# Cost-weighted pairing of the two PE row halves, with transposes and projection lanes redistributed over the beats

A Trainium2 kernel in Tile, reviewed for correctness before it was run.

## The reference

~~~python
import numpy as np
import jax
import jax.numpy as jnp
def _softmax(x, axis=-1):
    return jax.nn.softmax(x, axis=axis)
def _gelu(x):
    return jax.nn.gelu(x, approximate=True)
def _silu(x):
    return jax.nn.silu(x)
def _sigmoid(x):
    return jax.nn.sigmoid(x)
def _layernorm(x, axis=-1, eps=1e-05):
    m = jnp.mean(x, axis=axis, keepdims=True)
    v = jnp.var(x, axis=axis, keepdims=True)
    return (x - m) / jnp.sqrt(v + eps)
def _scatter_add(tgt, idx, src, axis=0):
    return tgt.at[idx].add(src)
def _segment_sum(src, seg, n):
    return jax.ops.segment_sum(src, seg, n)
kernel_name = 'mk_pixart_seq_d1_seqx_r4_5fe24f'
def setup_inputs(seed: int=0):
    np.random.seed(seed)
    _w = jnp.asarray
    def _rec_inputs():
        import jax
        import jax.numpy as jnp
        _rk = jax.random.key(seed)
        x = -0.0002928 + 1 * jax.random.normal(jax.random.fold_in(_rk, 1), (16, 256, 256), jnp.float32)
        _lenS = 256 - jax.random.randint(jax.random.fold_in(_rk, 7), (16,), 0, max(1, 256 // 4) + 1, jnp.int32)
        _lenS2 = 256 - jax.random.randint(jax.random.fold_in(_rk, 8), (16,), 0, max(1, 256 // 4) + 1, jnp.int32)
        cond_1024 = 0.0061147 + 1.02565 * jax.random.normal(jax.random.fold_in(_rk, 11), (16, 256), jnp.float32)
        _ctx_1024P = jax.random.normal(jax.random.fold_in(_rk, 12), (16, 16, 256), jnp.float32)
        _ctx_1024c = jax.random.dirichlet(jax.random.fold_in(_rk, 512), 0.3 * jnp.ones((16,), jnp.float32), (16, 256))
        _ctx_1024t = jnp.einsum('bsk,bkd->bsd', _ctx_1024c, _ctx_1024P)
        _ctx_1024t = _ctx_1024t * jax.lax.rsqrt(jnp.mean(jnp.square(_ctx_1024t)) + 1e-12) * 0.953939
        ctx_1024 = -0.00265004 + 0.998804 * (_ctx_1024t + 0.3 * jax.random.normal(jax.random.fold_in(_rk, 612), (16, 256, 256), jnp.float32))
        return (x, cond_1024, ctx_1024)
    x, cond_1024, ctx_1024 = _rec_inputs()
    def _L0_xcond_setup():
        import jax, jax.numpy as jnp
        import numpy as np
        LN_EPS = 1e-06
        def _ln(x):
            mu = jnp.mean(x, axis=-1, keepdims=True)
            var = jnp.var(x, axis=-1, keepdims=True)
            return (x - mu) * jax.lax.rsqrt(var + LN_EPS)
        key = jax.random.key(seed)
        H, NH = (256, 16)
        B, N, S = (4, 256, 77)
        MLP = int(H * 4.0)
        ks = jax.random.split(key, 20)
        s = 1.0 / np.sqrt(H)
        return {'x': jax.random.normal(ks[0], (B, N, H), jnp.float32), 'c': jax.random.normal(ks[1], (B, H), jnp.float32), 'context': jax.random.normal(ks[2], (B, S, H), jnp.float32), 'W_mod': jax.random.normal(ks[3], (H, 6 * H), jnp.float32) * s, 'b_mod': jnp.zeros((6 * H,), jnp.float32), 'W_qkv': jax.random.normal(ks[4], (H, 3 * H), jnp.float32) * s, 'b_qkv': jnp.zeros((3 * H,), jnp.float32), 'W_proj': jax.random.normal(ks[5], (H, H), jnp.float32) * s, 'b_proj': jnp.zeros((H,), jnp.float32), 'W_qc': jax.random.normal(ks[6], (H, H), jnp.float32) * s, 'b_qc': jnp.zeros((H,), jnp.float32), 'W_kvc': jax.random.normal(ks[7], (H, 2 * H), jnp.float32) * s, 'b_kvc': jnp.zeros((2 * H,), jnp.float32), 'W_cproj': jax.random.normal(ks[8], (H, H), jnp.float32) * s, 'b_cproj': jnp.zeros((H,), jnp.float32), 'W_mlp1': jax.random.normal(ks[9], (H, MLP), jnp.float32) * s, 'b_mlp1': jnp.zeros((MLP,), jnp.float32), 'W_mlp2': jax.random.normal(ks[10], (MLP, H), jnp.float32) * (1.0 / np.sqrt(MLP)), 'b_mlp2': jnp.zeros((H,), jnp.float32)}
    _L0_xcond_all = _L0_xcond_setup()
    _L0_xcond_in = {k: v for k, v in _L0_xcond_all.items() if k in ('W_mod', 'b_mod', 'W_qkv', 'b_qkv', 'W_proj', 'b_proj', 'W_qc', 'b_qc', 'W_kvc', 'b_kvc', 'W_cproj', 'b_cproj', 'W_mlp1', 'b_mlp1', 'W_mlp2', 'b_mlp2')}
    del _L0_xcond_all
    return {'x': x, 'cond_1024': cond_1024, 'ctx_1024': ctx_1024, 'L0_xcond_W_mod': _L0_xcond_in['W_mod'], 'L0_xcond_b_mod': _L0_xcond_in['b_mod'], 'L0_xcond_W_qkv': _L0_xcond_in['W_qkv'], 'L0_xcond_b_qkv': _L0_xcond_in['b_qkv'], 'L0_xcond_W_proj': _L0_xcond_in['W_proj'], 'L0_xcond_b_proj': _L0_xcond_in['b_proj'], 'L0_xcond_W_qc': _L0_xcond_in['W_qc'], 'L0_xcond_b_qc': _L0_xcond_in['b_qc'], 'L0_xcond_W_kvc': _L0_xcond_in['W_kvc'], 'L0_xcond_b_kvc': _L0_xcond_in['b_kvc'], 'L0_xcond_W_cproj': _L0_xcond_in['W_cproj'], 'L0_xcond_b_cproj': _L0_xcond_in['b_cproj'], 'L0_xcond_W_mlp1': _L0_xcond_in['W_mlp1'], 'L0_xcond_b_mlp1': _L0_xcond_in['b_mlp1'], 'L0_xcond_W_mlp2': _L0_xcond_in['W_mlp2'], 'L0_xcond_b_mlp2': _L0_xcond_in['b_mlp2']}
def reference(x, cond_1024, ctx_1024, L0_xcond_W_mod, L0_xcond_b_mod, L0_xcond_W_qkv, L0_xcond_b_qkv, L0_xcond_W_proj, L0_xcond_b_proj, L0_xcond_W_qc, L0_xcond_b_qc, L0_xcond_W_kvc, L0_xcond_b_kvc, L0_xcond_W_cproj, L0_xcond_b_cproj, L0_xcond_W_mlp1, L0_xcond_b_mlp1, L0_xcond_W_mlp2, L0_xcond_b_mlp2):
    import jax
    import jax.numpy as jnp
    def _L0_xcond_ref(x, c, context, W_mod, b_mod, W_qkv, b_qkv, W_proj, b_proj, W_qc, b_qc, W_kvc, b_kvc, W_cproj, b_cproj, W_mlp1, b_mlp1, W_mlp2, b_mlp2):
        import jax, jax.numpy as jnp
        import numpy as np
        LN_EPS = 1e-06
        def _ln(x):
            mu = jnp.mean(x, axis=-1, keepdims=True)
            var = jnp.var(x, axis=-1, keepdims=True)
            return (x - mu) * jax.lax.rsqrt(var + LN_EPS)
        B, N, H = x.shape
        NH = 16
        hd = H // NH
        scale = hd ** (-0.5)
        c_proj = jax.nn.silu(c) @ W_mod + b_mod
        shift_a, scale_a, gate_a, shift_m, scale_m, gate_m = jnp.split(c_proj, 6, axis=-1)
        def modulate(t, shift, sc):
            return t * (1 + sc[:, None]) + shift[:, None]
        x_norm = modulate(_ln(x), shift_a, scale_a)
        qkv = x_norm @ W_qkv + b_qkv
        q, k, v = jnp.split(qkv, 3, axis=-1)
        q = q.reshape(B, N, NH, hd).transpose(0, 2, 1, 3)
        k = k.reshape(B, N, NH, hd).transpose(0, 2, 1, 3)
        v = v.reshape(B, N, NH, hd).transpose(0, 2, 1, 3)
        attn_w = jax.nn.softmax(jnp.einsum('bhqd,bhkd->bhqk', q, k) * scale, axis=-1)
        attn_out = jnp.einsum('bhqk,bhkd->bhqd', attn_w, v)
        attn_out = attn_out.transpose(0, 2, 1, 3).reshape(B, N, H)
        attn_out = attn_out @ W_proj + b_proj
        x = x + gate_a[:, None] * attn_out
        S = context.shape[1]
        q_c = _ln(x) @ W_qc + b_qc
        kv_c = _ln(context) @ W_kvc + b_kvc
        k_c, v_c = jnp.split(kv_c, 2, axis=-1)
        q_c = q_c.reshape(B, N, NH, hd).transpose(0, 2, 1, 3)
        k_c = k_c.reshape(B, S, NH, hd).transpose(0, 2, 1, 3)
        v_c = v_c.reshape(B, S, NH, hd).transpose(0, 2, 1, 3)
        c_attn_w = jax.nn.softmax(jnp.einsum('bhqd,bhsd->bhqs', q_c, k_c) * scale, axis=-1)
        c_attn_out = jnp.einsum('bhqs,bhsd->bhqd', c_attn_w, v_c)
        c_attn_out = c_attn_out.transpose(0, 2, 1, 3).reshape(B, N, H)
        c_attn_out = c_attn_out @ W_cproj + b_cproj
        x = x + c_attn_out
        x_norm2 = modulate(_ln(x), shift_m, scale_m)
        h = jax.nn.gelu(x_norm2 @ W_mlp1 + b_mlp1)
        h = h @ W_mlp2 + b_mlp2
        x = x + gate_m[:, None] * h
        return x
    x = _L0_xcond_ref(x, cond_1024, ctx_1024, L0_xcond_W_mod, L0_xcond_b_mod, L0_xcond_W_qkv, L0_xcond_b_qkv, L0_xcond_W_proj, L0_xcond_b_proj, L0_xcond_W_qc, L0_xcond_b_qc, L0_xcond_W_kvc, L0_xcond_b_kvc, L0_xcond_W_cproj, L0_xcond_b_cproj, L0_xcond_W_mlp1, L0_xcond_b_mlp1, L0_xcond_W_mlp2, L0_xcond_b_mlp2)
    return x
_drawn_inputs = setup_inputs
def setup_inputs(seed=0):
    import zlib
    import numpy as np
    out = dict(_drawn_inputs(seed))
    spreads = {'L0_xcond_b_mod': (0.0, 0.1),
     'L0_xcond_b_qkv': (0.0, 0.1),
     'L0_xcond_b_proj': (0.0, 0.1),
     'L0_xcond_b_qc': (0.0, 0.571),
     'L0_xcond_b_kvc': (0.0, 0.1),
     'L0_xcond_b_cproj': (0.0, 0.1),
     'L0_xcond_b_mlp1': (0.0, 0.1),
     'L0_xcond_b_mlp2': (0.0, 0.1)}
    factors = {}
    for name, (base, spread) in spreads.items():
        noise = np.random.default_rng([zlib.crc32(name.encode()), seed]).standard_normal(out[name].shape)
        drawn = base * np.exp(spread * noise) if base else spread * noise
        out[name] = jnp.asarray(drawn.astype(out[name].dtype))
    for name, factor in factors.items():
        out[name] = (out[name] * factor).astype(out[name].dtype)
    return out
~~~

## The kernel before

This version passed the check below.

Parts that the change does not touch are left out, as marked.

~~~python
from collections import defaultdict
from itertools import chain, zip_longest
from contextlib import ExitStack
import concourse.bass as bass
import concourse.tile as tile
from concourse import mybir
from concourse.masks import make_identity
from concourse._compat import with_exitstack
F32 = mybir.dt.float32
F32R = mybir.dt.float32r
AF = mybir.ActivationFunctionType
ALU = mybir.AluOpType
AX = mybir.AxisListType
P = 128
EPS = 1e-6
@with_exitstack
def pixart_block(
    ctx: ExitStack,
    tc: tile.TileContext,
    x, cond, ctxt,
    W_mod, b_mod, W_qkv, W_proj, b_proj, W_qc, W_kvc,
    W_cproj, b_cproj, W_mlp1, W_mlp2, b_mlp2, bias_rows,
    out,
):
    nc = tc.nc
    B, N, H = x.shape
    NH = 16
    HD = H // NH
    SCALE = HD ** -0.5
    NT = N // P
    KC = H // P
    MLP = W_mlp1.shape[1]
    NF = MLP // P
# ... lines 34 to 42 left out
    E_ = {'M': ((-17, -12, -10, -1, 1), (0, 3, 4, 7, 9), (8, 11, 13, 15)), 'CUT': 8, 'LN': {'s': 'pool', 'c': 'pool', 'q': 'pool'}, 'ON': (1, 1, 1), 'L0': -16, 'L1': 1, 'S0': -7, 'A0': 0, 'T0': 1, 'H': (7, 11, 14, 15), 'S1': 5, 'A1': 7, 'L2': 9, 'T1': 9, 'S2': 32, 'AP': 23, 'DV': (0, 1), 'HP': (1, 0), 'BZ': {}, 'AV': {1: [(1, 2), (1, 3)], 9: [(0, 0), (0, 1)]}, 'AHEAD': (0, 0, 0, 0, 0, 2), 'W1P': [(-9, 1), (-8, 1), (-7, 1), (-6, 1), (-5, 1), (-5, 5), (-4, 1), (-4, 3), (-4, 5), (-3, 1), (-3, 3), (-3, 5), (-2, 1)], 'W2P': [(-4, 7), (-3, 0), (-3, 4), (-3, 6), (-3, 7), (-2, 2), (-2, 4), (-2, 6), (-1, 0), (-1, 1)], 'XP': 1, 'IL': 1, 'MF': 0, 'SH': 4, 'RAMP': 1, 'HA': 1, 'MP': 16, 'W': (7, 1, 0, 0), 'PRE': 'z0qp z0kp load rest ld2 one0 silu b12 brow L0a turn L0b b4 L0d scale T0t sc1 hik lok L1a T0h L1b T0l b4 shift hiq K0a L1d bk loq K0m K0h K0x0 K0x1 K0y0p K0y1p T1t K0l T1h K0l0 K0l1 bq T1l Q0a Q0m Q0h Q0x0 Q0y0p Q0x1 Q0y1p Q0l Q0l0 Q0l1 z1kp z1qp K1a K1b hiv lov Q1a Q1b K1x0 K1x1 K1y0 K1y1 K1l K1l0 K1l1 Q1x0 Q1x1 Q1y0 Q1y1 Q1l Q1l0 Q1l1 L2a L2b L2c V0a V0b bv b5 ld3', 'SL': {(-1, 0): 'V1a', (-1, 1): 'T2t T2h T2p vone z2kp z2qp', (-1, 2): 'V1b', (-1, 3): 'rest', (-1,4): 'M0 rest one1 ld4', (-1, 5): 'K2a L3a', (-1, 6): 'K2m L3b L3p L3c', (-1, 7): 'd3 one2 rest', (0, 0): 'd6 rest', (0, 1): 'rest', (0, 2): 'd3', (0, 4): 'rest', (1, 0): 'rest', (1, 2): 'rest', (1, 4): 'rest', (30, 0): 'd3', (30, 1): 'd2', (30, 2): 'd3', (30, 5): 'd3', (31, 1): 'd2'}}
    PE = InOrder(nc.tensor, True)
    ACT, DVE, POOL, SP = (InOrder(e, True) for e in (nc.scalar, nc.vector, nc.gpsimd, nc.sync))
    const = ctx.enter_context(tc.tile_pool(name="const", bufs=1))
    work = ctx.enter_context(tc.tile_pool(name="work", bufs=2))
    dram = ctx.enter_context(tc.tile_pool(name="dram", bufs=2, space=bass.MemoryType.DRAM))
    psum = ctx.enter_context(tc.tile_pool(name="psum", bufs=2, space=bass.MemoryType.PSUM))
    LONG, SHORT = "gen", "tr"
    ps_turn = [0]
    def ps_gen(name, tag=None):
        if tag is None and ps_turn[0] is not None:
            ps_turn[0] ^= 1
            tag = (SHORT, LONG)[ps_turn[0]]
        tag = tag or SHORT
        return psum.tile([P, 512], F32, tag=tag, name=name, bufs=2)
    wz = const.tile([P, P], F32, name="wz")
    DVE.memset(wz, 0.0)
    ident = const.tile([P, P], F32, name="ident")
    make_identity(nc, ident)
    mhalf = const.tile([P, 2], F32, name="mhalf")
    POOL.memset(mhalf, -0.5)
    big = [const.tile([P, 2, 8, N], F32R, name=f"big{i}") for i in range(3)]
    vts = [const.tile([P, NT, NH, 32], F32, name=f"v{i}") for i in range(3)]
    mxs = [const.tile([P, 160], F32, name=f"mx{i}") for i in range(3)]
    for t_ in mxs:
        POOL.memset(t_, 0.0)
    wself = const.tile([P, 16, H], F32R, name="wself")
    ones = const.tile([8, N], F32, name="ones")
    DVE.memset(ones, 1.0)
    BMOD, BQKV, BQC, BKVC, BM1 = 0, 12, 18, 20, 24
    ct_ = work.tile([B, 2, H], F32, tag="qkh", name="c_sb", bufs=3)
    c_sb, th = ct_[:, 0], ct_[:, 1]
    SP.dma_start(c_sb, cond)
    X = {}
    def tok(ap, b):
        return ap[b].rearrange("(t p) h -> p t h", p=P)
    def load_x(b):
        X[b] = work.tile([P, NT, H], F32, tag="x", name=f"x_{b}", bufs=5)
        SP.dma_start(X[b], tok(x, b))
    brow = const.tile([32, P], F32, name="brow")
    def stage(w_ap, c0, name, tag="pt", bufs=5, t=None, q=SP):
        if t is None:
            t = work.tile([P, KC, H], F32, tag=tag, name=name, bufs=bufs)
# ... lines 86 to 90 left out
    def wtile(name, c):
        return [const.tile([P, KC, c], F32R, name=f"{name}{s}") for s in ("h", "l")]
# ... lines 93 to 95 left out
    cpT = const.tile([P, 12, B], F32, name="cpT")
    bqkv = const.tile([P, 6, B], F32, name="bqkv")
    sc1 = const.tile([P, 2, 2, B], F32, name="sc1")
    bT = const.tile([P, 32], F32, name="bT")
    sT = const.tile([P, KC, B], F32, name="sT")
    cb = const.tile([P, H], F32, name="cb")
    gd = dram.tile([B, 4, H], F32, name="gd", bufs=1)
    cd = dram.tile([1, H], F32, name="cd", bufs=1)
    st = psum.tile([P, 2, 512], F32, tag="st", name="st", bufs=1)
    sp = psum.tile([P, 2, 512], F32, tag="s", name="s", bufs=1)
# ... lines 106 to 118 left out
    def cols_wide(dst, w, lhs, bias, name):
        row = work.tile([B, H], F32, tag="xg", name=f"row_{name}")
        pst = ps_gen(f"ps_{name}")
        for k in range(KC):
            PE.matmul(pst[:B, :H], lhs[:, k], w[:, k], start=(k == 0), stop=(k == KC - 1))
        ACT.copy(row, pst[:B, :H])
        yield
        pst = ps_gen(f"psc_{name}")
        for n in range(KC):
            PE.transpose(pst[:, n * B:(n + 1) * B], row[:, n * P:(n + 1) * P], ident[:B, :B])
# ... lines 129 to 133 left out
    ts = [work.tile([P, 2, KC, H], F32, tag="pt", name=f"wf{i}", bufs=5) for i in range(3)]
    wm0, wm1, wk, wq, wv = (ts[i // 2][:, i % 2] for i in range(5))
    dummy = const.tile([P, 2], F32, name="dummy")
    def f_load():
        X[0] = work.tile([P, NT, H], F32, tag="x", name="x_0", bufs=5)
# ... lines 139 to 155 left out
    def f_brow():
        pst = sp[:, 1, :32]
        PE.transpose(pst[:, :32], brow, ident[:32, :32])
        ACT.copy(bT, pst[:, :32])
# ... lines 160 to 173 left out
    def setup_rest():
        gb = work.tile([B, 2, 2, H], F32, tag="pt", name="gb", bufs=5)
        gA, bb = gb[:, 0], gb[:, 1]
        bc = const.tile([1, H], F32, name="bc")
# ... lines 178 to 181 left out
        wcp = stage(W_cproj, 0, "wcp_f", "x1", 5)
        yield
        pst = ps_gen("ps_ga")
        for k in range(KC):
            PE.matmul(pst[:B, :H], sT[:, k], wg[:, k], start=(k == 0), stop=(k == KC - 1))
        DVE.tensor_tensor(gA[:, 0], pst[:B, :H], bb[:, 0], ALU.add)
        yield
        pst = ps_gen("ps_pb")
        for k in range(KC):
            PE.matmul(pst[:B, :H], bqkv[:, 4 + k], wp[:, k], start=(k == 0), stop=(k == KC - 1))
        DVE.tensor_tensor(gA[:, 1], pst[:B, :H], bb[:, 1], ALU.add)
        DVE.tensor_tensor(gA[:, 1], gA[:, 1], gA[:, 0], ALU.mult)
        SP.dma_start(gd[:, 0:2], gA)
        yield
        pst = ps_gen("ps_cb")
        for k in range(KC):
            PE.matmul(pst[:1, :H], bT[:, BKVC + 2 + k:BKVC + 3 + k], wcp[:, k],
                      start=(k == 0), stop=(k == KC - 1))
        DVE.tensor_tensor(bc, pst[:1, :H], bc, ALU.add)
        SP.dma_start(cd, bc)
        yield
        wkc, wqc = stage(W_kvc, 0, "wkc_f", "g", 3), stage(W_qc, 0, "wqc_f", "c", 2)
        wvc = stage(W_kvc, H, "wvc_f", "x1", 5)
        yield
        split(Wp[0], Wp[1], wp)
        yield
        split(Wkc[0], Wkc[1], wkc)
        yield
        split(Wqc[0], Wqc[1], wqc)
        yield
        split(Wvc[0], Wvc[1], wvc)
        yield
        split(Wcp[0], Wcp[1], wcp)
    class Box:
        pass
    def layernorm(src, name):
        o = Box()
        def stats():
            o.st = work.tile([P, NT, 6], F32, tag="bnst", name=f"st_{name}")
            for t in range(NT):
                DVE.bn_stats(o.st[:, t], src()[:, t])
        def rstd(power=True):
            o.mv = work.tile([P, NT, 2], F32, tag="bnmv", name=f"mv_{name}")
            for t in range(NT):
                DVE.bn_aggr(o.mv[:, t], o.st[:, t])
            o.rs = work.tile([P, NT], F32, tag="rstd", name=f"rs_{name}")
            DVE.tensor_scalar(o.rs, o.mv[:, :, 1], EPS, None, ALU.add)
            if power:
                o.pow()
        def pow():
            POOL.tensor_tensor(o.rs, o.rs, mhalf, ALU.pow)
        def apply(eng=E_['LN'].get(name[0])):
            o.xn = work.tile([P, NT, H], F32, tag="xn", name=f"xn_{name}", bufs=3)
            if eng == "act":
                nb = work.tile([P, NT], F32, tag="nb", name=f"nb_{name}")
                DVE.scalar_tensor_tensor(nb, o.mv[:, :, 0], -1.0, o.rs, ALU.mult, ALU.mult)
            for t in range(NT):
                if eng == "act":
                    ACT.activation(o.xn[:, t], src()[:, t], AF.Identity, bias=nb[:, t:t + 1],
                                   scale=o.rs[:, t:t + 1])
                else:
                    (DVE if eng == "dve" else POOL).tensor_scalar(
                        o.xn[:, t], src()[:, t], o.mv[:, t, 0:1], o.rs[:, t:t + 1],
                        ALU.subtract, ALU.mult)
        o.steps, o.pow = [stats, rstd, apply], pow
        return o
    def whole(pieces, o):
        for i, p in enumerate(pieces):
            PE.transpose(o.ps[:, i * P:(i + 1) * P], p, ident)
    def after(name):
        gate = PE.nop()
        tc.add_manual_dep(gate.ins, name, mybir.DependencyInfo(
            mybir.DependencyClass.Sync, mybir.DependencyReason.DATA), reason="one bank, two halves of the array")
    def half_turns(pieces, o):
        done = []
        def half(h):
            rows = slice(64 * h, 64 * h + 64)
            for i, p in enumerate(pieces):
                if i == 0 and done:
                    after(done[0])
                ins = PE.transpose(o.ps[:, i * P + 64 * h:i * P + 64 * h + 64], p[rows], ident[rows, rows])
                if i == len(pieces) - 1:
                    done.append(ins.ins.name)
                yield
        return half(0), half(1)
    def transposed(src, name, scale=None, pool=False):
        o = Box()
        def pieces():
            o.ps = ps_gen(f"psT_{name}", SHORT)
            return [src()[:, t, f * P:(f + 1) * P] for f in range(KC) for t in range(NT)]
        def turn():
            whole(pieces(), o)
        def halves():
            return half_turns(pieces(), o)
        def evac():
            y = o.y = work.tile([P, KC, N], F32, tag="y", name=f"y_{name}", bufs=2)
            if scale is None:
                ACT.copy(y.rearrange("p k n -> p (k n)"), o.ps)
            else:
                for f in range(KC):
                    ACT.activation(y[:, f], o.ps[:, f * N:(f + 1) * N], AF.Identity, scale=scale[f])
        def cut():
            hi = work.tile([P, KC, N], F32R, tag="xTh", name=f"xTh_{name}", bufs=5)
            lo = work.tile([P, KC, N], F32R, tag="xTl", name=f"xTl_{name}", bufs=5)
            o.xT = (hi, lo)
            POOL.tensor_copy(hi, o.y)
            POOL.tensor_tensor(lo, o.y, hi, ALU.subtract)
        def high():
            hi = work.tile([P, KC, N], F32R, tag="xTh", name=f"xTh_{name}", bufs=5)
            lo = work.tile([P, KC, N], F32R, tag="xTl", name=f"xTl_{name}", bufs=5)
# ... lines 292 to 306 left out
        def low_pool():
            hi, lo = o.xT
            y = work.tile([P, KC, N], F32, tag="y", name=f"y_{name}", bufs=2)
# ... lines 310 to 317 left out
        o.turn, o.high, o.low = turn, high, low_pool if pool else low
        o.halves, o.evac, o.cut = halves, evac, cut
        return o
    def mm3(dst, W, f, xT):
# ... lines 322 to 331 left out
                PE.matmul(dst, a[:, k, t * P:(t + 1) * P], b[:, k],
                          start=(start and n == 0), stop=(stop and n == 3 * kn - 1))
                n += 1
    def lane(o, half):
        rows = slice(half * 64, half * 64 + 64)
        if half:
            after(o.seen)
        for low in (False, True):
            for f in range(2):
                for k in range(KC):
                    for a, b in (((1, 0),) if low else ((0, 0), (0, 1))):
                        xT, W = o.src.xT, o.W
                        x_, w_ = xT[a][rows, k], W[b][rows, k]
                        if o.tok:
                            x_ = x_[:, f * P:(f + 1) * P]
                        else:
                            w_ = w_[:, f * P:(f + 1) * P]
                        ins = PE.matmul(o.ps[:, f * N:(f + 1) * N], *((x_, w_) if o.tok else (w_, x_)),
                                        start=o.fresh, stop=(half == 1 and low and k == KC - 1),
                                        skip_group_check=True)
                        o.seen = ins.ins.name
                        o.fresh = False
                        yield
    def lane0(x):
        if x:
            x.ps, x.fresh = ps_gen(f"ps_{x.name}", LONG), True
        return lane(x, 0) if x else iter(())
    def lane1(y):
        return lane(y, 1) if y else iter(())
    def take(it, n):
        for _ in range(n):
            next(it, None)
            yield
    def beside(a, b):
        for _ in zip_longest(chain(*a), chain(*b)):
            pass
    def to_stack(W, src, bias, dst, which, name):
        o = Box()
        lo_row = (2, 1)[which]
        o.W, o.src, o.tok, o.name = W, src, False, name
        def first():
            o.ps = ps_gen(f"ps_{name}", LONG)
            mm3(o.ps[:, 0:N], W, 0, src.xT)
        def third():
            mm3(o.ps[:, N:], W, 1, src.xT)
        def second():
            third()
            high()
        def high():
            o.hi = work.tile([P, KC, N], F32R, tag="qkh", name=f"h_{name}", bufs=3)
            for f in range(KC):
                ACT.activation(o.hi[:, f], o.ps[:, f * N:(f + 1) * N], AF.Identity, bias=bias[f])
        def low():
            o.lo = work.tile([P, KC, N], F32R, tag="qkl", name=f"l_{name}", bufs=3)
            for f in range(KC):
                DVE.scalar_tensor_tensor(o.lo[:, f], o.ps[:, f * N:(f + 1) * N], bias[f], o.hi[:, f],
                                         ALU.add, ALU.subtract)
        def low_pool():
            o.lo = work.tile([P, KC, N], F32R, tag="qkl", name=f"l_{name}", bufs=3)
            y = work.tile([P, KC, N], F32, tag="A", name=f"y_{name}", bufs=1)
# ... lines 392 to 410 left out
    def to_v(W, src, vt, name):
        o = Box()
        o.W, o.src, o.tok, o.name = W, src, True, f"v_{name}"
        def first():
            o.ps = ps_gen(f"psv_{name}", SHORT)
            mm3_tok(o.ps[:, 0:H], src.xT, 0, W)
        def second():
            mm3_tok(o.ps[:, H:], src.xT, 1, W)
            keep()
        def keep():
            ACT.copy(vt[:, :, :, 0:HD], o.ps.rearrange("p (t h i) -> p t h i", t=NT, h=NH))
        o.steps = [first, second]
        o.keep = keep
        return o
    X1 = {}
    G = {}
    X2d = dram.tile([B, N, H], F32, name="x2d", bufs=1)
    def load(u):
        if u.kind == "s":
            load_x(u.b)
        else:
            u.ct = work.tile([P, NT, H], F32, tag="c", name=f"c_{u.b}")
# ... lines 433 to 435 left out
    def build_pre(u):
        b = u.b
        u.mx = mxs[u.n % 3]
        if u.kind == "s":
            ln = layernorm(lambda: X[b], f"s{b}")
            u.ln = [ln]
            T = transposed(lambda: ln.xn, f"s{b}", [sc1[:, 0, f, b:b + 1] for f in range(KC)])
# ... lines 443 to 446 left out
        else:
            lc = layernorm(lambda: u.ct, f"c{b}")
            lx = layernorm(lambda: X1[b], f"q{b}")
            u.ln = [lc, lx]
            Tc = transposed(lambda: lc.xn, f"c{b}", pool=True)
            Tx = transposed(lambda: lx.xn, f"q{b}", pool=True)
            u.T = [Tc, Tx]
            u.K = to_stack(Wkc, Tc, [bT[:, BKVC + f:BKVC + f + 1] for f in range(KC)], u.k, 1, f"kc{b}")
            u.Q = to_stack(Wqc, Tx, [bT[:, BQC + f:BQC + f + 1] for f in range(KC)], u.q, 0, f"qc{b}")
            u.V = to_v(Wvc, Tc, u.v, f"c{b}")
    def build_post(u):
        b, name = u.b, f"{u.kind}{u.b}"
        W = Wp if u.kind == "s" else Wcp
        o = Box()
        def begin():
            if u.kind == "c":
                return
            G[b] = work.tile([P, 2, H], F32, tag="g", name=f"g_{b}", bufs=3)
            SP.dma_start(G[b].rearrange("p a h -> p (a h)"),
                         gd[b, 0:2].rearrange("a h -> (a h)").partition_broadcast(P))
        def gate():
            if u.kind == "c":
                return
            o.xg = work.tile([P, NT, H], F32, tag="xg", name=f"xg_{b}")
            POOL.tensor_tensor(o.xg, X[b], bc_t(G[b][:, 1]), ALU.add)
        def pieces(hf):
            o.ps = ps_gen(f"psA{hf}_{name}", SHORT)
            return [u.oT[hf][:, r, t * P:(t + 1) * P] for t in range(NT) for r in range(2)]
        def turn(hf):
# ... lines 476 to 478 left out
        def norm(hf):
            if hf == 0:
                o.A = work.tile([P, NT, H], F32, tag="A", name=f"A_{name}", bufs=1)
            pv = o.ps.rearrange("p (x h c) -> p x h c", x=4, h=4)
            rc = work.tile([P, 4, 4, 1], F32, tag="rc", name=f"rc{hf}_{name}")
            DVE.reciprocal(rc, pv[:, :, :, HD:HD + 1])
            A = o.A.rearrange("p t (r f) -> p (t r) f", r=2)[:, :, 64 * hf:64 * hf + 64]
            DVE.tensor_tensor(A.rearrange("p x (h i) -> p x h i", h=4),
                              pv[:, :, :, 0:HD], rc.to_broadcast([P, 4, 4, HD]), ALU.mult)
        aT = transposed(lambda: o.A, f"a{name}", pool=True)
        def proj(half):
            if half == 0:
                o.ps = ps_gen(f"psP_{name}")
            for t in range(NT):
                for k in range(KC):
                    for a, b in (((1, 0),) if half else ((0, 0), (0, 1))):
                        PE.matmul(o.ps[:, t * H:(t + 1) * H], aT.xT[a][:, k, t * P:(t + 1) * P], W[b][:, k],
                                  start=(half == t == k == b == 0), stop=(half == 1 and t == NT - 1 and k == KC - 1),
                                  skip_group_check=True)
        def end():
            t1 = work.tile([P, NT, H], F32, tag="t1", name=f"t1_{name}")
            o.t1 = t1
            ACT.copy(t1.rearrange("p t h -> p (t h)"), o.ps)
        def add():
            t1 = o.t1
            if u.kind == "s":
                POOL.tensor_tensor(t1, t1, bc_t(G[b][:, 0]), ALU.mult)
                X1[b] = work.tile([P, NT, H], F32, tag="x1", name=f"x1_{b}", bufs=5)
# ... lines 507 to 510 left out
        def store():
            if u.kind == "c":
                SP.dma_start(tok(X2d, b), o.out)
        o.W, o.src, o.tok, o.name = W, aT, True, f"P_{name}"
        o.aT, o.begin, o.gate, o.turn, o.norm, o.proj, o.end, o.add, o.store = aT, begin, gate, turn, norm, proj, end, add, store
        u.post, o.halves = o, halves
        o.hurry = u.kind == "s" and b in (0, B - 1)
    def heads(g):
        return [(par, 2 * g + j) for j in range(2) for par in range(2)]
    turn_of_s = [0]
    def s_tile(u, g, par, t, bank=None, home=sp):
        alone = bank is None
        if alone:
            turn_of_s[0] ^= 1
            bank = turn_of_s[0]
        apart = isinstance(home, tuple)
        for j in range(2):
            PE.matmul((home[bank] if apart else home[:, bank])[:, j * N:(j + 1) * N],
                      u.q[par * 64:par * 64 + 63, 2 * g + j, t * P:(t + 1) * P],
                      u.k[par * 64:par * 64 + 63, 2 * g + j, :], start=True, stop=True)
            if j == 0:
                yield
        mx = u.mx[:, 128 * (g // 2):128 * (g // 2) + 16].rearrange("p (r a t) -> p r a t", r=2, a=4)
        a = slice(2 * (g % 2), 2 * (g % 2) + 2)
        if alone or apart:
            src = home[bank] if apart else sp[:, bank]
            DVE.tensor_reduce(mx[:, par, a, t], src.rearrange("p (j n) -> p j n", j=2),
                              AX.X, ALU.max)
        elif bank == 1:
            DVE.tensor_reduce(mx[:, :, a, t], home.rearrange("p r (j n) -> p r j n", j=2),
                              AX.X, ALU.max)
        yield
    def m_part(u, hf):
        u.pm = ps_gen(f"psm_{u.n}_{hf}", SHORT)
        PE.transpose(u.pm[:, :P], u.mx[:, 32 * hf:32 * hf + P], ident)
        m_send(u, hf)
    def m_halves(u, hf):
        o = Box()
        o.ps = u.pm = ps_gen(f"psm_{u.n}_{hf}", SHORT)
        return half_turns([u.mx[:, 32 * hf:32 * hf + P]], o)
    def m_send(u, hf):
        m = work.tile([P, P], F32R, tag="m", name=f"m_{u.n}_{hf}", bufs=1)
        at = 96 * hf
        ACT.mul(m[at:at + 16], u.pm[at:at + 16, :P], -1.0)
        for par in range(2):
            SP.dma_start(u.q[par * 64 + 63:par * 64 + 64, 4 * hf:4 * hf + 4, :].bitcast(F32),
                         m[at + par * 8:at + (par + 1) * 8].bitcast(F32))
    def t_part(u, pair, par, st):
        for c in range(NT):
# ... lines 560 to 562 left out
            if c == 0:
                yield
        yield
    def exp(u, pair, st):
        u.pt[pair] = work.tile([P, 2, NT, N], F32, tag="pt", name=f"pt_{u.n}_{pair}", bufs=5)
# ... lines 568 to 574 left out
    def in_turn(*pieces):
        for _ in range(2):
            for f in pieces:
                next(f)
    def av_part(u, g):
        if g % 2 == 0:
            u.po = ps_gen(f"o_{u.n}_{g}", SHORT).rearrange("p (g n) -> p g n", g=2)
        for c in range(NT):
            for h in range(4):
# ... lines 584 to 586 left out
        if g % 2 == 1:
            oT = work.tile([P, 2, N], F32, tag="oT", name=f"oT_{u.n}_{g}")
            last = u.n == nu - 1 and g == 3
            (DVE.tensor_copy if last else ACT.copy)(oT.rearrange("p g n -> p (g n)"),
                                                    u.po.rearrange("p g n -> p (g n)"))
# ... lines 592 to 598 left out
    for n, (kind, b) in enumerate(seq):
# ... lines 600 to 604 left out
        units.append(u)
    nu = len(units)
    M = {}
    def mlp_load(b):
        m = M[b] = Box()
        m.h, m.hT = {}, {}
        m.xt = work.tile([P, NT, H], F32, tag="x", name=f"x2_{b}", bufs=5)
# ... lines 612 to 620 left out
    def mlp_residual(b):
        m = M[b]
        m.g = work.tile([P, 2, H], F32, tag="g", name=f"gm_{b}", bufs=3)
        SP.dma_start(m.g.rearrange("p a h -> p (a h)"),
                     gd[b, 2:4].rearrange("a h -> (a h)").partition_broadcast(P))
        m.xg = work.tile([P, NT, H], F32, tag="xg", name=f"xmg_{b}")
        DVE.tensor_tensor(m.xg, m.xt, bc_t(m.g[:, 1]), ALU.add)
    def mlp_T(b):
        m = M[b]
        pst = ps_gen(f"psT_m{b}", SHORT)
        for f in range(KC):
            for t in range(NT):
                PE.transpose(pst[:, f * N + t * P:f * N + (t + 1) * P],
                             m.ln.xn[:, t, f * P:(f + 1) * P], ident)
        y = work.tile([P, KC, N], F32, tag="y", name=f"xTf_m{b}", bufs=2)
# ... lines 636 to 647 left out
    NCH = NF // 2
    def mlp_first(b, c, park=None):
        ph = ps_gen(f"ph_{b}_{c}", LONG).rearrange("p (j n) -> p j n", j=2)
        for j in range(2):
            mm3(ph[:, j], W1, 2 * c + j, M[b].xT)
        if park is not None:
            kept = work.tile([P, 2, N], F32, tag=park[0], name=f"hk_{b}_{c}", bufs=park[1])
# ... lines 655 to 659 left out
    def mlp_gelu(b, c):
        ph = M[b].h.pop(c)
        hf = work.tile([P, 2, N], F32, tag="pt", name=f"hf_{b}_{c}", bufs=5)
        hh = work.tile([P, 2, N], F32R, tag="qkh", name=f"hh_{b}_{c}", bufs=3)
        hl = work.tile([P, 2, N], F32R, tag="qkl", name=f"hl_{b}_{c}", bufs=3)
# ... lines 665 to 673 left out
    def mlp_second(b, c):
        m = M[b]
        hT = m.hT.pop(c)
        if c == 0:
            m.po = [(sp, st)[b % 2][:, t, :H] for t in range(NT)]
        for t in range(NT):
            mm3_tok(m.po[t], hT, t, [W2[0][:, 2 * c:2 * c + 2], W2[1][:, 2 * c:2 * c + 2]],
                    kn=2, start=(c == 0), stop=(c == NCH - 1))
        if c == NCH - 1:
            t1 = work.tile([P, NT, H], F32, tag="t1", name=f"mt_{b}")
            for t in range(NT):
                DVE.tensor_tensor(t1[:, t], m.po[t], m.g[:, 0], ALU.mult)
            y = work.tile([P, NT, H], F32, tag="x1", name=f"y_{b}", bufs=5)
# ... lines 687 to 691 left out
    def mlp_w1():
        wf = []
        SP.dma_start(cb, cd[0].partition_broadcast(P))
        for j in range(4):
            wf.append(stage(W_mlp1, j * H, f"w1_{j}", "x"))
            yield
        wm = []
        for c in (3, 4):
            wm.append(stage(W_mod, c * H, f"wmod{c}", "g", 3))
            yield
        parts = (cols_wide(cpT[:, 6 + k:8 + k], wm[k // 2], sT, bT[:, BMOD + 6 + k:BMOD + 8 + k], f"cpm{k}")
                 for k in (0, 2))
        mod = (x for p in parts for x in (p, p))
        def cut(j):
            c = slice(j * H, (j + 1) * H)
            split(W1[0][:, :, c], W1[1][:, :, c], wf[j], hp=1)
        m = next(mod)
        next(m)
        yield
        cut(0)
        yield
        cut(1)
        yield
        next(m, None)
        next(mod)
        m = next(mod)
        next(m)
        yield
        cut(2)
        yield
        cut(3)
        yield
        next(m, None)
        DVE.tensor_scalar(sc1[:, 1], cpT[:, 8:10], 1.0, None, ALU.add)
    def mlp_w2():
        wf = []
        for j in range(4):
            wf.append(work.tile([P, 2, H], F32, tag="x", name=f"w2_{j}", bufs=5))
            SP.dma_start(wf[j], W_mlp2[j * H:(j + 1) * H].rearrange("(k p) c -> p k c", p=P))
            yield
        wgm = stage(W_mod, 5 * H, "wgm", "g", 3)
        gB, bb = [work.tile([B, 2, H], F32, tag="c", name=n) for n in ("gB", "bb2")]
        SP.dma_start(bb[:, 0], b_mod[5 * H:6 * H].partition_broadcast(B))
        SP.dma_start(bb[:, 1], b_mlp2.partition_broadcast(B))
        for j, t in enumerate(wf):
            yield
            split(W2[0][:, 2 * j:2 * j + 2], W2[1][:, 2 * j:2 * j + 2], t, hp=1)
        yield
        pst = ps_gen("ps_gm")
        for k in range(KC):
            PE.matmul(pst[:B, :H], sT[:, k], wgm[:, k], start=(k == 0), stop=(k == KC - 1))
# ... lines 743 to 745 left out
    for u in units:
        build_pre(u)
        build_post(u)
    at = defaultdict(list)
    w1, w2, rest = mlp_w1(), mlp_w2(), setup_rest()
    u0, u1 = units[:2]
# ... lines 752 to 791 left out
    for n in range(40):
        word[f"b{n}"] = lambda n=n: busy(n, sp[:, 0])
        word[f"d{n}"] = lambda n=n: busy(n, ps_gen("ps_warm", SHORT))
        word[f"c{n}"] = lambda n=n: busy(n, st[:, 1])
    for n in (2, 3, 4):
# ... lines 797 to 800 left out
    word["M0"] = lambda: m_part(u0, 0)
    word["rest"] = lambda: next(rest, None)
    word["vone"] = lambda: [POOL.memset(v[:, :, :, HD:], 1.0) for v in vts]
    for n, f in (("load", f_load), ("silu", f_silu), ("turn", f_turn), ("brow", f_brow),
# ... lines 805 to 811 left out
    for p, ws in E_['SL'].items():
        at[p] += [word[w] for w in ws.split()]
    ACT.on, POOL.on, SP.on = E_['ON']
    at_end = defaultdict(list)
# ... lines 816 to 822 left out
    def unit(n):
        return units[n] if 0 <= n < nu else None
    def visit(n, k, home=sp):
        v, e = unit(n + 1), k
        s = []
        if v:
            s = [s_tile(v, e // 2, par, e % 2, par, home) for par in range(2)]
        if n < 0:
            in_turn(*s)
            return
        bank = sp if n == nu - 1 and k % 2 else st
        t = [t_part(units[n], k, par, bank) for par in range(2)]
        in_turn(*s)
        in_turn(*t)
        later.append(lambda: exp(units[n], k, bank))
    none = (), ()
    rest_x = rest_y = ()
    def beat(n, k):
        nonlocal rest_x, rest_y
        if n < 0:
            visit(n, k, (st, sp)[k % 2])
            return
        cur, prev, nxt = unit(n), unit(n - 1), unit(n + 1)
        q2, q3, q4 = (v if v and v.n >= m else None
                      for v, m in zip(map(unit, (n + 2, n + 3, n + 4)), (1, 2, 3)))
        p1, p2, p3 = (v and v.post for v in map(unit, (n - 1, n - 2, n - 3)))
        apart = n > nu - 4
        if n - 2 > nu - 5:
            p2 = None
        if n - 3 > nu - 5 or p3 and p3.hurry:
            p3 = None
        lc = q4 if q4 and q4.kind == "c" else None
        ls = q4 if q4 and q4.kind == "s" else None
        lx = q3 if q3 and q3.kind == "c" else None
        late = lx and lx.b in (0, 1, B - 2, B - 1)
        early = lc if lc and lc.b not in (0, 1, B - 2, B - 1) else None
        if k == 0 and q2:
            q2.K.high()
            q2.K.send_high()
        if k == 2 and p2:
            p2.end()
        if k == 4 and q2:
            q2.Q.high()
            q2.Q.send_high()
        if k == 6 and q2:
            q2.V.keep()
        light = k == 6 and nxt and 3 < n < nu - 4 and not lx
        home = sp
        if light:
            home = sp[:, 0], ps_gen("s1", SHORT)
        elif nxt and n * 8 + k >= nu * 8 - 17 and k % 2:
            home = ps_gen("s0", LONG), ps_gen("s1", LONG)
        visit(n, k, home)
        exps()
        if k == 0:
            if prev:
                av_part(prev, 2)
                av_part(prev, 3)
            if q2:
                q2.K.low()
                q2.K.send_low()
            if p3:
                p3.add()
            if ls and n > 0:
                load(ls)
            if lc:
                lc.ln[0].steps[0]()
            if p1:
                p1.gate()
        elif k == 1:
            m = m_halves(cur, 1) if cur else none
            x, y = lane0(q2 and q2.Q), lane1(p2)
            beside([m[0], x], [take(y, 4), m[1], y])
            if cur:
                m_send(cur, 1)
            if lc:
                lc.ln[0].steps[1]()
                lc.ln[0].steps[2]()
        elif k == 2:
            T = q3.T[0].halves() if q3 else none
            A = p1.halves(1) if prev else none
            x, y = lane0(q2 and q2.V), lane1(q2 and q2.Q)
            beside([T[0], A[0], take(x, 2)], [take(y, 10)])
            rest_x, rest_y = [x], [T[1], A[1], y]
            if p2 and p2.hurry:
                p2.add()
        elif k == 3:
            beside(rest_x, rest_y)
            if q3:
                q3.T[0].evac()
                q3.T[0].cut()
            if prev:
                p1.norm(1)
        elif k == 4:
            if cur:
                av_part(cur, 0)
                av_part(cur, 1)
            if q2:
                q2.Q.low()
                q2.Q.send_low()
            if p3:
                p3.store()
            if late:
                for f in lx.ln[1].steps:
                    f()
            if ls and not late:
                ls.ln[0].steps[0]()
                ls.ln[0].steps[1](False)
        elif k == 5:
            m = m_halves(nxt, 0) if nxt else none
            aT = p1.aT.halves() if prev else none
            x, y = lane0(q3 and q3.K), lane1(q2 and q2.V)
            beside([m[0], take(x, 7), aT[0], x], [take(y, 2), aT[1], m[1], y])
            if nxt:
                m_send(nxt, 0)
            if prev:
                p1.aT.evac()
                p1.aT.cut()
            if ls and late:
                for f in ls.ln[0].steps:
                    f()
            elif ls:
                ls.ln[0].pow()
                ls.ln[0].steps[2]()
            if early:
                early.ln[1].steps[0]()
            v = unit(n + 5)
            if v and v.kind == "c":
                load(v)
        elif k == 6:
            if cur:
                cur.post.begin()
            T = lx.T[1].halves() if lx else none
            A = cur.post.halves(0) if cur else none
            y = lane1(q3 and q3.K)
            beside([T[0], A[0]], [take(y, 8 if lx else 4)])
            rest_y = [T[1], A[1], y]
            if early:
                early.ln[1].steps[1]()
                early.ln[1].steps[2]()
            if prev and apart:
                p1.proj(0)
                p1.proj(1)
        elif k == 7:
            beside([lane0(None if apart else p1)], rest_y)
            if lx:
                lx.T[1].evac()
                lx.T[1].cut()
            if prev and apart:
                p1.end()
                p1.add()
                p1.store()
            if cur:
                cur.post.norm(0)
    ps_turn[0] = None
    for n in range(-1, nu):
        ACT.on = E_['ON'][0] or n >= nu - 1
        for k in range(8):
            beat(n, k)
            for f in at[n, k]:
                f()
            if (n - nu, k) in W1P:
                next(w1, None)
            if (n - nu, k) in W2P:
                next(w2, None)
            for q in (2 * k, 2 * k + 1):
                for f in at_end[n - nu, q]:
                    f()
    last = units[-1]
# ... lines 992 to 994 left out
    pst = iter([lambda: o.turn(1), lambda: o.norm(1),
                lambda: (o.aT.turn(), o.aT.high()), o.aT.low,
                lambda: o.proj(0), lambda: o.proj(1), lambda: (o.end(), o.add(), o.store())])
    chunks = [(b, c) for b in range(B) for c in range(NCH)]
    mlp_first(*chunks[4])
    mlp_gelu(*chunks[0])
    next(pst)()
    mlp_first(*chunks[5])
    next(pst)()
    for i, (b, c) in enumerate(chunks):
        ACT.on = i < E_['AP']
# ... lines 1006 to 1024 left out
_P = 'L0_xcond_'
_INS = ['x', 'cond_1024', 'ctx_1024'] + [_P + n for n in (
    'W_mod', 'b_mod', 'W_qkv', 'W_proj', 'b_proj', 'W_qc', 'W_kvc',
    'W_cproj', 'b_cproj', 'W_mlp1', 'W_mlp2', 'b_mlp2')] + ['bias_rows']
_OUTS = [((16, 256, 256), 'float32')]
def _layout(inputs):
    import numpy as _np
    def heads_inner(a):
        s = a.shape
# ... lines 1034 to 1042 left out
def kernel(**inputs):
    import numpy as _np
    import concourse.bacc as _bacc
    import concourse.tile as _tile
    from concourse import mybir as _mybir
    from concourse.bass_utils import run_bass_kernel_spmd as _run
    nc = _bacc.Bacc("TRN2", target_bir_lowering=False, num_devices=1)
    arrays, args = {}, []
    for name, a in _layout(inputs).items():
        arrays[f"in_{name}_dram"] = a
        args.append(nc.dram_tensor(f"in_{name}_dram", a.shape, _mybir.dt.from_np(a.dtype), kind="ExternalInput").ap())
    for i, (shape, dtype) in enumerate(_OUTS):
        dt = _mybir.dt.from_np(_np.dtype(dtype))
        args.append(nc.dram_tensor(f"out_{i}_dram", shape, dt, kind="ExternalOutput").ap())
# ... lines 1057 to 1061 left out
~~~

## The change

The change makes `beside` pair work on the lower and upper 64 PE rows by estimated cost instead of one instruction against one: a half transpose counts `HALF = 0.53` and a lane matmul counts 1. The beats are rearranged so that one lane transposes a tile's first half while the other transposes another tile's second half, with projection matmuls between them. Transposes now finish in the beat that starts them. The V projection is spread over beats 5 and 6, and the special `light` score bank is dropped.

~~~diff
--- before.py
+++ after.py
@@ -1,6 +1,6 @@
 from collections import defaultdict
-from itertools import chain, zip_longest
+from itertools import chain
 from contextlib import ExitStack
 import concourse.bass as bass
 import concourse.tile as tile
 from concourse import mybir
@@ -247,8 +247,9 @@
         return o
     def whole(pieces, o):
         for i, p in enumerate(pieces):
             PE.transpose(o.ps[:, i * P:(i + 1) * P], p, ident)
+    HALF = 0.53
     def after(name):
         gate = PE.nop()
         tc.add_manual_dep(gate.ins, name, mybir.DependencyInfo(
             mybir.DependencyClass.Sync, mybir.DependencyReason.DATA), reason="one bank, two halves of the array")
@@ -261,9 +262,9 @@
                     after(done[0])
                 ins = PE.transpose(o.ps[:, i * P + 64 * h:i * P + 64 * h + 64], p[rows], ident[rows, rows])
                 if i == len(pieces) - 1:
                     done.append(ins.ins.name)
-                yield
+                yield HALF
         return half(0), half(1)
     def transposed(src, name, scale=None, pool=False):
         o = Box()
         def pieces():
@@ -350,22 +351,23 @@
                                         start=o.fresh, stop=(half == 1 and low and k == KC - 1),
                                         skip_group_check=True)
                         o.seen = ins.ins.name
                         o.fresh = False
-                        yield
+                        yield 1
     def lane0(x):
         if x:
             x.ps, x.fresh = ps_gen(f"ps_{x.name}", LONG), True
         return lane(x, 0) if x else iter(())
     def lane1(y):
         return lane(y, 1) if y else iter(())
     def take(it, n):
         for _ in range(n):
-            next(it, None)
-            yield
+            yield next(it, 1)
     def beside(a, b):
-        for _ in zip_longest(chain(*a), chain(*b)):
-            pass
+        ab, at = [chain(*a), chain(*b)], [0, 0]
+        while min(at) < 1e9:
+            i = at[1] < at[0]
+            at[i] += next(ab[i], 1e9)
     def to_stack(W, src, bias, dst, which, name):
         o = Box()
         lo_row = (2, 1)[which]
         o.W, o.src, o.tok, o.name = W, src, False, name
@@ -863,15 +865,10 @@
             p2.end()
         if k == 4 and q2:
             q2.Q.high()
             q2.Q.send_high()
-        if k == 6 and q2:
-            q2.V.keep()
-        light = k == 6 and nxt and 3 < n < nu - 4 and not lx
         home = sp
-        if light:
-            home = sp[:, 0], ps_gen("s1", SHORT)
-        elif nxt and n * 8 + k >= nu * 8 - 17 and k % 2:
+        if nxt and n * 8 + k >= nu * 8 - 17 and k % 2:
             home = ps_gen("s0", LONG), ps_gen("s1", LONG)
         visit(n, k, home)
         exps()
         if k == 0:
@@ -901,19 +898,19 @@
         elif k == 2:
             T = q3.T[0].halves() if q3 else none
             A = p1.halves(1) if prev else none
             x, y = lane0(q2 and q2.V), lane1(q2 and q2.Q)
-            beside([T[0], A[0], take(x, 2)], [take(y, 10)])
-            rest_x, rest_y = [x], [T[1], A[1], y]
+            beside([T[0], take(x, 5), A[0]], [A[1], take(y, 5), T[1]])
+            rest_x, rest_y = [x], [y]
+            if q3:
+                q3.T[0].evac()
+                q3.T[0].cut()
             if p2 and p2.hurry:
                 p2.add()
         elif k == 3:
-            beside(rest_x, rest_y)
-            if q3:
-                q3.T[0].evac()
-                q3.T[0].cut()
             if prev:
                 p1.norm(1)
+            beside(rest_x, rest_y)
         elif k == 4:
             if cur:
                 av_part(cur, 0)
                 av_part(cur, 1)
@@ -931,14 +928,15 @@
         elif k == 5:
             m = m_halves(nxt, 0) if nxt else none
             aT = p1.aT.halves() if prev else none
             x, y = lane0(q3 and q3.K), lane1(q2 and q2.V)
-            beside([m[0], take(x, 7), aT[0], x], [take(y, 2), aT[1], m[1], y])
-            if nxt:
-                m_send(nxt, 0)
+            beside([m[0], take(x, 4), aT[0], take(x, 3)], [aT[1], take(y, 1), m[1], take(y, 6)])
+            rest_x, rest_y = [x], [y]
             if prev:
                 p1.aT.evac()
                 p1.aT.cut()
+            if nxt:
+                m_send(nxt, 0)
             if ls and late:
                 for f in ls.ln[0].steps:
                     f()
             elif ls:
@@ -953,19 +951,19 @@
             if cur:
                 cur.post.begin()
             T = lx.T[1].halves() if lx else none
             A = cur.post.halves(0) if cur else none
-            y = lane1(q3 and q3.K)
-            beside([T[0], A[0]], [take(y, 8 if lx else 4)])
-            rest_y = [T[1], A[1], y]
+            beside([A[0], *rest_x, T[0]], [T[1], *rest_y, A[1]])
+            if q2:
+                q2.V.keep()
             if early:
                 early.ln[1].steps[1]()
                 early.ln[1].steps[2]()
             if prev and apart:
                 p1.proj(0)
                 p1.proj(1)
         elif k == 7:
-            beside([lane0(None if apart else p1)], rest_y)
+            beside([lane0(None if apart else p1)], [lane1(q3 and q3.K)])
             if lx:
                 lx.T[1].evac()
                 lx.T[1].cut()
             if prev and apart:
~~~

## The check

The check is the build for the chip, then a run in the instruction-level simulator with its race detector on. The run must end, and the outputs must be finite and agree with the reference within bounds. The ways it can end:

A. it passes
B. a data race: two accesses to the same memory (SBUF, PSUM or DRAM) that nothing orders, a PSUM bank conflict among them
C. a semaphore race: a wait that different increments can meet, or an increment or clear that is not ordered with a wait and can change what the wait sees
D. deadlock or hang: instructions wait on each other for ever, whether the build finds the cycle, the simulator stops, or the run times out
E. NaN or inf turns up in an output or on the way
F. wrong values: finite, but they differ from the reference by more than the check allows
G. a read of memory that was never written or still holds another tile's data, or an access out of bounds
H. the build refuses the kernel: no space, an operand or instruction that the hardware rules do not allow, or a check of the builder such as low-precision accumulation
I. the chip stops the program with an error

## The review, before the run

**What must hold.** `half_turns` writes both row halves of a tile into one PSUM bank, at `o.ps[:, i * P + 64 * h:...]`. The only thing ordering them is `if i == 0 and done: after(done[0])`. `done` is filled when one half issues its last piece, so the other half must not begin before that. If the halves start together, `done` is empty and no gate is emitted. The Trainium skill's PSUM page says that writes from different row tiles into one bank and quadrant collide, and that software must order them.

**`beside` itself.** Every generator yields a number and `take` pads an empty iterator with 1, so the loop ends. A bare empty iterator costs nothing, unlike `take` of one.

**Beat 1.** `m[0]` ends at 0.53 and `m[1]` starts after `take(y, 4)`, at 4. Safe.

**Beat 2.** `T[0]` and `A[1]` end at 2.12. `A[0]` and `T[1]` start at 7.12, or at 5 when the partner is missing. The `take` padding holds this even with `q2` or `q3` absent. Safe.

**Beat 5.** `aT[1]` ends at 2.12 and `aT[0]` starts at 4.53, or 4 without `m`. `m[1]` starts at 3.12, or at 1 without `aT`, after `m[0]` at 0.53. Safe.

**Beat 6.** The call is `beside([A[0], *rest_x, T[0]], [T[1], *rest_y, A[1]])`. In the steady state each rest holds 12 − 7 = 5 matmuls, so `A[1]` starts at 7.12, or at 5 without `T`. `A[0]` is done at 2.12. Safe.

The tail is different. The batch is 16, so `nu` = 32.
- n = 29: `q2` is unit 31, so `rest_y` still holds 5 matmuls and `A[1]` starts at 5. Safe.
- n = 30 and 31: `q2` and `q3` are None. `lane0(None)` and `lane1(None)` are `iter(())`, so beat 5 leaves `rest_x` and `rest_y` with nothing and no padding. `lx` is None, so `T` is `none`. `cur` exists, so `A = cur.post.halves(0)` is real.

The call reduces to `beside([A[0]], [A[1]])`. At `[0, 0]` the first lane issues piece 0 on rows 0–63. At `[0.53, 0]` the second lane issues piece 0 on rows 64–127 with `done == []`, so there is no `after`. All eight transposes alternate between row halves into the same `psA0` bank, ungated. The old code used `take(y, 8 if lx else 4)`, which padded, and left `A[1]` to beat 7. This is the place that deserves the least trust.

The columns are disjoint, so the values would probably be right. The fault is the unordered writes into one bank.

**LONG slots (2).** P and Q are live in beat 1, Q and V in 2–3, V and K in 5–6, K and P in 7. `q2.V.keep()` now follows V's last matmul in beat 6 and precedes P's allocation in beat 7. At (29, 7) `s0` and `s1` find V already kept and no K or P. No cycle.

**SHORT slots (2).** T and A in beat 2, `m` and `aT` in 5, A and T in 6. With `apart`, T is absent, so A and the projection fit. Removing `light` only frees a slot. The `d3` fillers and weight-preparation words have a slot at their positions.

**Lanes.** K's first half ends in beat 6 and its second half starts in beat 7, gated by `after(o.seen)`. V's first half ends in beat 3 and its second starts in 5. Q's halves run in beats 1 and 2–3. All are in order.

**SBUF and numerics.** The earlier `T[0].cut()` keeps `xTh` within its 5 buffers. `norm(1)` follows both halves of A. `m_send` after `aT.evac` still lands before the next unit's `t_part`. The matmul arithmetic does not change.

Chances: A 14, B 78, C 1, D 3, E 0.5, F 1, G 0.5, H 1, I 1.

Forecast: B.

## The result

The version failed with a data race.

~~~text
PsumBankConflict: PSUM bank conflict (core 0): PE WRITE(psA0_c14_11614) and the earlier PE WRITE(psA0_c14_11614) both use PSUM bank 4, partitions 0-31, and nothing orders them: the earlier instruction is PE instruction #7191 and engine PE is only synchronized with PE instructions through #7179. PSUM collision: two Tensor Engine matmuls from different row tiles (stationary operands at SBUF partitions 0 and 64, tiling mode 64x128) write the same PSUM bank quadrant (partitions 0-127 and 0-127) without ordering. The PE array runs different row tiles of one tiling mode concurrently; on trn2 this is NRT error 1004 (PSUM_COLLISION) at 4 or more fp32 columns per matmul and silently wrong sums at 1-2 columns. Order the two with a semaphore wait, or put them on different banks. (neuron-cc's scheduler fences such pairs, in a pass concourse does not run; Tile serializes the accesses to each PSUM bank.)
Prior Instruction I-11615 :  PE Matmult wait:S[Activation_49]>=664 out=[dt.float32@psA0_c14_11614_set:[[512, 128], [1, 64]]] in=[dt.float32@ident_68_set:[[128, 64], [1, 64]], dt.float32@oT_30_1_11556_set:[[512, 64], [1, 128]]] start_tensor_calc=True stop_tensor_calc=True is_transpose=True tile_size=(64, 128) tile_position=(0, 0) 
Current Instruction I-11616 :  PE Matmult out=[dt.float32@psA0_c14_11614_set+64:[[512, 128], [1, 64]]] in=[dt.float32@ident_68_set+8256:[[128, 64], [1, 64]], dt.float32@oT_30_1_11556_set+32768:[[512, 64], [1, 128]]] start_tensor_calc=True stop_tensor_calc=True is_transpose=True tile_size=(64, 128) tile_position=(64, 0) 
~~~

## The repair

A later version passed the same check. Against the failing version:

~~~diff
--- before.py
+++ after.py
@@ -832,19 +832,19 @@
         if n < 0:
             in_turn(*s)
             return
         bank = sp if n == nu - 1 and k % 2 else st
         t = [t_part(units[n], k, par, bank) for par in range(2)]
         in_turn(*s)
         in_turn(*t)
         later.append(lambda: exp(units[n], k, bank))
     none = (), ()
-    rest_x = rest_y = ()
+    rest_x = rest_y = iter(())
     def beat(n, k):
         nonlocal rest_x, rest_y
         if n < 0:
             visit(n, k, (st, sp)[k % 2])
             return
         cur, prev, nxt = unit(n), unit(n - 1), unit(n + 1)
         q2, q3, q4 = (v if v and v.n >= m else None
                       for v, m in zip(map(unit, (n + 2, n + 3, n + 4)), (1, 2, 3)))
         p1, p2, p3 = (v and v.post for v in map(unit, (n - 1, n - 2, n - 3)))
@@ -894,28 +894,28 @@
                 m_send(cur, 1)
             if lc:
                 lc.ln[0].steps[1]()
                 lc.ln[0].steps[2]()
         elif k == 2:
             T = q3.T[0].halves() if q3 else none
             A = p1.halves(1) if prev else none
             x, y = lane0(q2 and q2.V), lane1(q2 and q2.Q)
             beside([T[0], take(x, 5), A[0]], [A[1], take(y, 5), T[1]])
-            rest_x, rest_y = [x], [y]
+            rest_x, rest_y = x, y
             if q3:
                 q3.T[0].evac()
                 q3.T[0].cut()
             if p2 and p2.hurry:
                 p2.add()
         elif k == 3:
             if prev:
                 p1.norm(1)
-            beside(rest_x, rest_y)
+            beside([rest_x], [rest_y])
         elif k == 4:
             if cur:
                 av_part(cur, 0)
                 av_part(cur, 1)
             if q2:
                 q2.Q.low()
                 q2.Q.send_low()
             if p3:
                 p3.store()
@@ -924,19 +924,19 @@
                     f()
             if ls and not late:
                 ls.ln[0].steps[0]()
                 ls.ln[0].steps[1](False)
         elif k == 5:
             m = m_halves(nxt, 0) if nxt else none
             aT = p1.aT.halves() if prev else none
             x, y = lane0(q3 and q3.K), lane1(q2 and q2.V)
             beside([m[0], take(x, 4), aT[0], take(x, 3)], [aT[1], take(y, 1), m[1], take(y, 6)])
-            rest_x, rest_y = [x], [y]
+            rest_x, rest_y = x, y
             if prev:
                 p1.aT.evac()
                 p1.aT.cut()
             if nxt:
                 m_send(nxt, 0)
             if ls and late:
                 for f in ls.ln[0].steps:
                     f()
             elif ls:
@@ -946,19 +946,19 @@
                 early.ln[1].steps[0]()
             v = unit(n + 5)
             if v and v.kind == "c":
                 load(v)
         elif k == 6:
             if cur:
                 cur.post.begin()
             T = lx.T[1].halves() if lx else none
             A = cur.post.halves(0) if cur else none
-            beside([A[0], *rest_x, T[0]], [T[1], *rest_y, A[1]])
+            beside([A[0], take(rest_x, 5), T[0]], [T[1], take(rest_y, 5), A[1]])
             if q2:
                 q2.V.keep()
             if early:
                 early.ln[1].steps[1]()
                 early.ln[1].steps[2]()
             if prev and apart:
                 p1.proj(0)
                 p1.proj(1)
         elif k == 7:
~~~

## Which parts matter

Each of these was run through the same check:

- only the part of the repair at lines 841 to 841 (from `rest_x = rest_y = ()`) of the failing version: failed with a data race, as before
- the repair without its part at lines 841 to 841 (from `rest_x = rest_y = ()`) of the failing version: passed the check

## Why

The fault is in beat 6: `beside([A[0], *rest_x, T[0]], [T[1], *rest_y, A[1]])`. It relies on `T[1]` and `rest_y` to delay `A[1]` until `A[0]` is done. Near the end of the unit list both are empty.

`half_turns` emits its gate only under `if i == 0 and done:`. `done` gets an entry when one half issues its last piece. If the other half's first piece comes earlier, no `after` is emitted, and none is added later.

The tool's names fix the trip. `oT_30_1` is built from `u.n` and `g`, so the unit is 30. `psA0_c14` is `pieces(0)` of that unit's post step, which beat 6 of n = 30 starts with `cur.post.halves(0)`.

With 16 batches of two units, `nu` is 32. At n = 30, `unit(32)` and `unit(33)` do not exist, so `q2` and `q3` are None.
- In beat 5, `lane0` and `lane1` return `iter(())`. The `take` calls in that beat are padded, but the lists left for beat 6 hold only an exhausted iterator each.
- `lx` comes from `q3`, so `T` is `none`.

What remains is `A[0]` against `A[1]`. At `[0, 0]` the choice `at[1] < at[0]` is false, so lane 0 issues piece 0 on rows 0–63 and reaches 0.53. Then 0 < 0.53 holds, and lane 1 issues piece 0 on rows 64–127 while `done` is still empty.

Those are I-11615 at `tile_position=(0, 0)` and I-11616 at `tile_position=(64, 0)`. The second output starts at `+64`, which is `i * P + 64 * h` with i = 0 and h = 1. Both write the same bank, and I-11616 carries no wait.

The curing line of the repair is `beside([A[0], take(rest_x, 5), T[0]], [T[1], take(rest_y, 5), A[1]])`. `take` yields 1 for each missing item, so `take(rest_y, 5)` holds `A[1]` until cost 5. `A[0]` has issued its four pieces by 2.12, so `done` is filled and `after(done[0])` is emitted. In the steady state each remainder is 12 − 7 = 5 matmuls, so the same call issues them all. This is a real cure: the gate puts a dependency between the two halves.

`rest_x, rest_y = x, y` in beat 5 goes with it, because `take` calls `next` on an iterator and not on a list. The same change in beat 2, with `beside([rest_x], [rest_y])` in beat 3, keeps the variables in that form and leaves the order alone.

The initial value `rest_x = rest_y = iter(())` has nothing to do with the fault. That part alone failed as before, and the repair without it passed. Beats with n < 0 return early, and beat 2 assigns both names before beat 3 reads them.

`take(rest_x, 5)` should not matter for the race. `T[0]` exists only when `lx` does, hence when `q3` does, and then `rest_x` holds five real matmuls. Padding only the second lane is not run.

By the same count n = 31 would collide too, but the tool message reports only the conflict at n = 30, so that is not shown. Whether the simulated values would have been right is not shown either.

## On a chip

It would do harm on a chip: the Trainium skill's PSUM page reports that two TensorE writes from different row tiles of one tiling mode into one bank and quadrant raise error 1004 at four or more fp32 columns per matmul, and these transposes write 64. The tool message says the same. No chip run of this kernel is shown, so what the bank would hold afterwards is not settled.

## The review in hindsight

The forecast was right and named the place. The deciding step was taking beat 6 to the tail: "`lane0(None)` and `lane1(None)` are `iter(())`, so beat 5 leaves `rest_x` and `rest_y` with nothing and no padding." Together with the earlier remark that a bare empty iterator costs nothing, unlike a `take` of one, this gave the collapse to `beside([A[0]], [A[1]])`. The tool confirms n = 30, the bank `psA0` and the pair rows 0 and 64.

The comparison with the old `take(y, 8 if lx else 4)`, which padded, already pointed to the form of the repair.

One flaw: "The columns are disjoint, so the values would probably be right" draws a conclusion about the values that nothing shown supports, although the columns are indeed disjoint. The rule goes by bank and quadrant, and the tool flagged this pair although its columns are disjoint. The forecast did not depend on that sentence.

## What to carry to other kernels

When ordering is emitted only if the other party has already been seen, check every trip where the fillers between the two parties can be empty: the first trips, the last ones, and those with an optional partner missing. A padded helper and a bare exhausted iterator look alike in the steady state, and differ when the work runs out. For two halves of the PE array that write one PSUM bank and quadrant in one tiling mode, count the cost at which each half starts and ends, and require a wait or an explicit drain between them whatever columns they use.
